# A change to a kernel

A Trainium2 kernel in raw Bass. Each change is traced through the code before it is run; then its result is given, and at the end why.

## The inputs

From the reference program:

~~~python
kernel_name = 'mk_gnn_resnorm_d4_gnn_r32_8f9b25'
~~~

The reference program's inputs, by name, type and shape:

~~~text
x: float32 [50000, 128]
src: int32 [25000]
dst: int32 [25000]
edge_attr_16: float32 [25000, 16]
L0_gnn_W_neigh: float32 [256, 128]
L0_gnn_b_neigh: float32 [128]
L1_gnn_W1: float32 [128, 128]
L1_gnn_W2: float32 [128, 128]
L2_gnn_Wl: float32 [512, 128]
L2_gnn_bl: float32 [512]
L2_gnn_Wr: float32 [512, 128]
L2_gnn_br: float32 [512]
L2_gnn_We: float32 [512, 16]
L2_gnn_att: float32 [4, 128]
L2_gnn_conv_bias: float32 [128]
L2_gnn_g1: float32 [128]
L2_gnn_beta1: float32 [128]
L2_gnn_W1: float32 [256, 128]
L2_gnn_b1: float32 [256]
L2_gnn_W2: float32 [128, 256]
L2_gnn_b2: float32 [128]
L2_gnn_g2: float32 [128]
L2_gnn_beta2: float32 [128]
L3_gnn_W1: float32 [128, 128]
L3_gnn_att_src1: float32 [2, 64]
L3_gnn_att_dst1: float32 [2, 64]
L3_gnn_b1: float32 [128]
L3_gnn_Wsk1: float32 [128, 128]
L3_gnn_bsk1: float32 [128]
L3_gnn_W2: float32 [128, 128]
L3_gnn_att_src2: float32 [2, 64]
L3_gnn_att_dst2: float32 [2, 64]
L3_gnn_b2: float32 [128]
L3_gnn_Wsk2: float32 [128, 128]
L3_gnn_bsk2: float32 [128]
~~~

## The kernel

This version passes the check below. Parts that the changes do not touch are left out, as marked.

~~~python
from contextlib import ExitStack
import numpy as np
import concourse.bass as bass
from concourse import mybir
F32, I32, F16, BF16, U16 = mybir.dt.float32, mybir.dt.int32, mybir.dt.float16, mybir.dt.bfloat16, mybir.dt.uint16
ALU, ACT, AX = mybir.AluOpType, mybir.ActivationFunctionType, mybir.AxisListType
P = 128
D = 128
NODES, EDGES = 50000, 25000
GB = 4
BLOCK = P * GB
SLOT = 6
NB = -(-NODES // BLOCK)
NPAD = NB * BLOCK
GC, SLOTS = 7, 4
TURN = GC * SLOTS
J = TURN * -(-EDGES // (P * TURN))
# ... lines 18 to 24 left out
LOW = 256
HIGH = NPAD // LOW
# ... lines 27 to 33 left out
STEPB = 6
WORDS = STEPB + 2
STEPS = -(-(TILES + J - 1) // (HOTS * STEPB)) * HOTS * STEPB
BATCHES = STEPS // STEPB
# ... lines 38 to 45 left out
assert NPAD % LOW == 0 and HIGH <= LOW and J % TURN == 0
assert NPAD % TILE == 0 and TILES % EV == 0 and TILE_TURN % RING == 0 and LAST_TILES % 4 == 0 and LAST_TILES >= FED and EPAD % TILE == 0 and EQ <= P and J == 2 * EQ and STEPS <= 512
class Phase:
# ... lines 49 to 58 left out
    def sb(self, name, shape, dt=F32):
        return self.stack.enter_context(self.nc.sbuf_tensor(f"{self.name}_{name}", shape, dt))
    def ps(self, name, shape, dt=F32):
        return self.stack.enter_context(self.nc.psum_tensor(f"{self.name}_{name}", shape, dt))
    def sem(self, name):
        s = self.nc.alloc_semaphore(f"{self.name}_{name}")
        self.sems.append(s)
        return s
    def __enter__(self):
        return self
    def __exit__(self, *e):
        if e[0] is None:
# ... lines 71 to 75 left out
def slot_sems(ph, name, slots=SLOT):
# ... lines 77 to 81 left out
def order_sem(ph, name, per_turn=1):
# ... lines 83 to 88 left out
def done(engine, sems, turn, s, per_turn=1):
# ... lines 90 to 93 left out
def free(engine, sems, turn, s, per_turn=1):
    if sems.order:
        assert sems.base == SLOT * per_turn
        engine.wait_ge(sems[s], (turn * SLOT + s + 1) * per_turn)
        return
    assert sems.base == 1
    engine.wait_ge(sems[s], turn * per_turn + 1)
def bank_free(engine, sems, turn, s, per_turn=1, banks=1):
# ... lines 102 to 111 left out
def constants(nc, keep, stack):
    def sb(name, shape, dt=F32):
        return stack.enter_context(nc.sbuf_tensor(name, shape, dt))
    keep.ident, keep.ones = sb("ident", [P, P]), sb("ones", [P, P])
    keep.ident_h, keep.ones_h = sb("ident_h", [P, P], F16), sb("ones_h", [P, P], F16)
    keep.tri_h, keep.iota_h = sb("tri_h", [P, P], F16), sb("iota_h", [P, LOW], F16)
# ... lines 118 to 121 left out
    with Phase(nc, "const") as ph:
        node_i, from_one_i, chunk_i = ph.sb("node_i", [P, TILE], I32), ph.sb("from_one_i", [P, STEPS], I32), ph.sb("chunk_i", [P, 2], I32)
        iota_i, filled, iota_done = ph.sb("iota_i", [P, LOW], I32), ph.sem("filled"), ph.sem("iota_done")
        shaped = ph.sem("shaped")
        with nc.Block() as block:
            @block.gpsimd
            def _(pool):
# ... lines 129 to 131 left out
                pool.iota(iota_i[:, :], [[1, LOW]], base=0, channel_multiplier=0).then_inc(iota_done, 1)
# ... lines 133 to 155 left out
def sort_pass(nc, keep, name, words, digits, high, load, target):
    with Phase(nc, name, freed="written") as ph:
# ... lines 158 to 162 left out
        place = ph.sb("place", [P, SLOTS, GC])
        place_i = ph.sb("place_i", [P, SLOTS, GC], I32)
# ... lines 165 to 181 left out
        placed, go = ph.sem("placed"), ph.sem("go")
        scattered, written = slot_sems(ph, "scattered", SLOTS), slot_sems(ph, "written", SLOTS)
        with nc.Block() as block:
# ... lines 185 to 192 left out
            def _(dve):
# ... lines 194 to 202 left out
                op, by = (ALU.logical_shift_right, LOW.bit_length() - 1) if high else (ALU.bitwise_and, LOW - 1)
# ... lines 204 to 227 left out
                with dve.Fori(0, TURNS) as turn:
                    for s in range(SLOTS):
                        hot(turn, s, digs2_ready, hot2_ready)
                        dve.wait_ge(hot2_ready, turn * SLOTS + s + 1)
                        for k in range(GC):
                            c = s * GC + k
                            dve.wait_ge(run_ready, turn * TURN + c + 1)
                            dve.tensor_tensor_reduce(junk[:, c % 4, :], onehot[:, s, k, :], run_ps[c % 4][:, 0:digits],
                                                     1.0, 0.0, ALU.mult, ALU.add, place[:, s, k:k + 1]).then_inc(ranked, 1)
                        free(dve, written, turn, s)
                        dve.wait_ge(ranked, turn * TURN + (s + 1) * GC + 4)
                        dve.tensor_copy(place_i[:, s, :], place[:, s, :]).then_inc(placed, 1)
                        dve.tensor_copy(pay_s[:, s, :, :], pay[:, bass.ds(turn * TURN + s * GC, GC), :]).then_inc(placed, 1)
# ... lines 241 to 272 left out
            def _(pool):
                with pool.Fori(0, TURNS) as turn:
                    for s in range(SLOTS):
                        pool.wait_ge(placed, turn * (2 * SLOTS) + 2 * s + 2)
                        pool.sem_inc(go, 1)
                        for k in range(GC):
                            pool.indirect_dma_start(
                                out=target, out_offset=bass.IndirectOffsetOnAxis(ap=place_i[:, s, k:k + 1], axis=0),
# ... lines 281 to 283 left out
def load_edges(nc, src, dst, attr):
    def load(block, ph, pay, loaded):
        ends = ph.sb("ends", [P, 2, J], I32)
        ends_in = ph.sem("ends_in")
        n = 16 if attr is not None else 0
        @block.sync
        def _(sp):
            keys = (dst, src) if attr is not None else (src, dst)
            for i, a in enumerate(keys):
                sp.dma_start(ends[:, i, :], a.rearrange("(p j) -> p j", p=P)).then_inc(ends_in, 16)
            if attr is not None:
# ... lines 295 to 318 left out
def edge_tables(nc, keep, name, rows, words, stack, full):
    e = Edges()
    def sb(n, shape, dt=F32):
        return stack.enter_context(nc.sbuf_tensor(f"{name}_{n}", shape, dt))
# ... lines 323 to 339 left out
        ph = more.enter_context(Phase(nc, name + "t"))
        pay, key = ph.sb("pay", [P, J, words]), ph.sb("key", [P, J])
        after, before = ph.sb("after", [P, 1]), ph.sb("before", [P, 1])
# ... lines 343 to 445 left out
class Places:
    def __init__(self, engine, sem, first):
        self.engine, self.sem, self.first, self.n = engine, sem, first, 0
# ... lines 449 to 452 left out
    def wait(self, place):
        self.engine.wait_ge(self.sem, self.first + place)
# ... lines 455 to 464 left out
def attention_sum(nc, keep, name, e, agg, rows, weight, tail):
    groups = J // GC
    with Phase(nc, name) as ph:
        fixed, carry_ps = ph.sb("fixed", [P, ROW]), ph.ps("carry_ps", [P, 512])
        weighed, added, summed = ph.sem("weighed"), ph.sem("added"), ph.sem("summed")
# ... lines 470 to 472 left out
        with nc.Block() as block:
            @block.gpsimd
            def _(pool):
# ... lines 476 to 478 left out
                for g in range(groups):
                    pool.wait_ge(summed, g + 1)
# ... lines 481 to 490 left out
            def _(dve):
                dve.memset(fixed[:, :], 0.0).then_inc(cleared, 1)
                dve.tensor_copy(rows[:, :, D:ROW], tail[:, :, :].rearrange("p w j -> p j w")).then_inc(tailed, 1)
                for g in range(groups):
# ... lines 495 to 507 left out
                    dve.sem_inc(summed, 1)
# ... lines 509 to 512 left out
            def _(pe):
                pe.wait_ge(summed, groups)
                pe.matmul(carry_ps[:, 0:D], e.carry[:, :], rows[:, J - 1, 0:D], start=True, stop=True).then_inc(carried, 1)
def edge_sum(nc, keep, name, e, agg, prepare):
    out_width = agg.shape[1]
    with Phase(nc, name, freed="written") as ph:
# ... lines 519 to 523 left out
        step, summed = ph.sem("step"), ph.sem("summed")
        carried, fix_in, fix_done, fix_out = ph.sem("carried"), ph.sem("fix_in"), ph.sem("fix_done"), ph.sem("fix_out")
        with nc.Block() as block:
# ... lines 527 to 534 left out
            def _(pool):
                bound = pool.to_reg(NPAD - 1)
                pool.wait_ge(cleared, 2)
                for g in range(J // GC):
                    pool.wait_ge(summed, g + 1)
# ... lines 540 to 548 left out
            def _(dve):
# ... lines 550 to 553 left out
                for turn in range(TURNS):
                    count = Places(dve, step, turn * per_turn)
                    for s in range(SLOTS):
# ... lines 557 to 566 left out
                        dve.sem_inc(summed, 1)
                    assert count.n == per_turn
# ... lines 569 to 572 left out
            def _(pe):
                pe.wait_ge(summed, TURNS * SLOTS)
                pe.matmul(carry_ps[:, 0:D], e.carry[:, :], msg[:, SLOTS - 1, GC - 1, 0:D], start=True, stop=True)\
                    .then_inc(carried, 1)
def walk_tables(nc, keep, name, rows, words, stack, kept=None, krel_rows=None):
    e = Edges()
    if krel_rows is not None:
        e.tile_hot = kept.enter_context(nc.sbuf_tensor(f"{name}_tile_hot", [EQ, 2, STEPS], F32))
        e.chunk_hot = kept.enter_context(nc.sbuf_tensor(f"{name}_chunk_hot", [P, len(STEP_BLOCKS), 2, EQ], F32))
    def sb(n, shape, dt=F32):
        return (stack if kept is None else kept).enter_context(nc.sbuf_tensor(f"{name}_{n}", shape, dt))
    e.other_i, e.krel = sb("other_i", [P, J], I32), sb("krel", [P, STEPS])
    e.table, e.close = sb("table", [1, BATCHES, WORDS], I32), sb("close", [1, TILES], I32)
    def lay_out(ph, block, banks, banks_free):
# ... lines 587 to 589 left out
        first, starts, seen = ph.sb("first", [EQ, 2]), ph.sb("starts", [EQ, 2]), ph.sb("seen", [EQ, 2])
        begun, opened = ph.sb("begun", [EQ, 2, STEPS], BF16), ph.sb("opened", [EQ, 2, TILES], BF16)
        chosen, tile_off = ph.sb("chosen", [EQ, 2, STEPS], BF16), ph.sb("tile_off", [P, STEPS])
        chunk_i, tile_i = ph.sb("chunk_i", [1, BATCHES, STEPB], I32), ph.sb("tile_i", [1, BATCHES, STEPB], I32)
        bank_i, four_i = ph.sb("bank_i", [1, BATCHES, STEPB], I32), ph.sb("four_i", [1, BATCHES, STEPB], I32)
        row_i = ph.sb("row_i", [1, BATCHES, STEPB], I32)
# ... lines 596 to 601 left out
        if krel_rows is not None:
# ... lines 603 to 607 left out
        if krel_rows is None:
# ... lines 609 to 612 left out
        def _(act):
            act.wait_ge(turned, 1)
            act.activation(e.other_i[:, :].rearrange("p (q h) -> p h q", h=2), other_ps[:, :, 0:EQ], ACT.Copy)
            if krel_rows is not None:
# ... lines 617 to 624 left out
                    act.dma_start(krel_rows[first:first + n, :], krel_b[0:n, b, :]).then_inc(krel_out, 16)
                act.wait_ge(krel_out, 16 * len(STEP_BLOCKS))
        @block.vector
        def _(dve):
            link = linked(dve, chain)
            dve.wait_ge(loaded, 16)
            link(dve.tensor_copy(key_i[:, :], pay[:, :, 0]))
            link(dve.tensor_scalar(high_i[:, :], key_i[:, :], LOW.bit_length() - 1, None, ALU.logical_shift_right))
            link(dve.tensor_copy(first[:, :], high_i[:, :].rearrange("q (h r) -> q h r", h=2)[:, :, 0]))
            link(dve.memset(first[0:1, 0:1], 0.0))
            link(dve.tensor_tensor(starts[:, :], first[:, :], keep.chunk_no[0:EQ, :], ALU.add))
            link(dve.tensor_scalar(seen[:, :], first[:, :], 1.0, None, ALU.add))
            for h in range(2):
                dve.tensor_scalar(begun[:, h, :], keep.from_one[0:EQ, :], starts[:, h:h + 1], None, ALU.is_ge)\
                    .then_inc(marked, 1)
            for h in range(2):
                dve.tensor_scalar(opened[:, h, :], keep.from_one[0:EQ, 0:TILES], seen[:, h:h + 1], None, ALU.is_ge)\
                    .then_inc(marked, 1)
            link(dve.tensor_scalar(low_i[:, :], key_i[:, :], LOW - 1, None, ALU.bitwise_and))
            dve.tensor_copy(high[:, :], high_i[:, :]).then_inc(marked, 1)
            dve.tensor_copy(low[:, :], low_i[:, :]).then_inc(marked, 1)
            dve.wait_ge(counted, 1)
            for h in range(2):
                dve.tensor_scalar(chosen[:, h, :], begun_ps[0:EQ, 0:STEPS], keep.chunk_no[0:EQ, h:h + 1], None, ALU.is_equal)\
                    .then_inc(picked, 1)
            link(dve.tensor_tensor(tile_off[:, :], begun_ps[:, 0:STEPS], keep.from_one[:, :], ALU.subtract))
            if krel_rows is not None:
                link(dve.tensor_scalar(tile_no[:, :], tile_off[0:EQ, :], -1.0, 1.0, ALU.mult, ALU.add))
                for h in range(2):
                    dve.tensor_scalar(e.tile_hot[:, h, :], tile_no[:, :], keep.chunk_no[0:EQ, h:h + 1], None, ALU.is_equal)
            flat = [a[:, :, :].rearrange("o b k -> o (b k)") for a in (chunk_i, tile_i)]
            link(dve.tensor_scalar(flat[0], begun_ps[0:1, 0:STEPS], -1.0, None, ALU.add))
            link(dve.tensor_scalar(flat[1], tile_off[0:1, :], -1.0, None, ALU.mult))
            link(dve.tensor_scalar(bank_i[:, :, :], tile_i[:, :, :], RING - 1, BANK_BIT, ALU.bitwise_and, ALU.logical_shift_left))
            link(dve.tensor_scalar(four_i[:, :, :], chunk_i[:, :, :], 2, None, ALU.logical_shift_right))
            link(dve.tensor_scalar(row_i[:, :, :], chunk_i[:, :, :], ROW, None, ALU.mult))
            dve.tensor_tensor(e.table[:, :, 0:STEPB], row_i[:, :, :], bank_i[:, :, :], ALU.bitwise_or)
            dve.tensor_scalar(e.table[:, :, STEPB], four_i[:, :, STEPB - 1], 1.0, None, ALU.add)
            dve.tensor_scalar(e.table[:, :, STEPB + 1], tile_i[:, :, STEPB - 1], 1.0, None, ALU.add)
            dve.scalar_tensor_tensor(e.close[:, :], opened_ps[0:1, 0:TILES], float(HOTS * STEPB - 1),
                                     keep.from_one[0:1, 0:TILES], ALU.add, ALU.add)
            dve.wait_ge(keyed, 1)
            link(dve.tensor_tensor(tile_off[:, :], tile_off[:, :], high_ps[:, 0:STEPS], ALU.add))
            link(dve.scalar_tensor_tensor(e.krel[:, :], tile_off[:, :], float(TILE), low_ps[:, 0:STEPS], ALU.mult, ALU.add))
            dve.sem_inc(related, 1)
        @block.tensor
        def _(pe):
            banks_free(pe)
            pe.wait_ge(loaded, 16)
            for h in range(2):
                ins = pe.transpose(other_ps[:, h, 0:EQ], pay[:, h * P:(h + 1) * P, 1], keep.ident[0:EQ, 0:EQ])
            ins.then_inc(turned, 1)
            pe.wait_ge(marked, 6)
            for h in range(2):
                pe.matmul(begun_ps[:, 0:STEPS], keep.ones_b[0:EQ, :], begun[:, h, :], start=h == 0, stop=h == 1)
            for h in range(2):
                ins = pe.matmul(opened_ps[:, 0:TILES], keep.ones_b[0:EQ, :], opened[:, h, :], start=h == 0, stop=h == 1)
            ins.then_inc(counted, 1)
            pe.wait_ge(picked, 2)
            for of, to in ((high, high_ps), (low, low_ps)):
                for h in range(2):
                    ins = pe.matmul(to[:, 0:STEPS], of[:, h * P:(h + 1) * P], chosen[:, h, :], start=h == 0, stop=h == 1)
            ins.then_inc(keyed, 1)
            if krel_rows is not None:
                for b, (first, n) in enumerate(STEP_BLOCKS):
                    for h in range(2):
                        ins = pe.matmul(step_ps[0:n, b, h * EQ:(h + 1) * EQ], chosen[:, h, first:first + n],
                                        keep.ident_b[0:EQ, 0:EQ], start=True, stop=True)
                ins.then_inc(step_turned, 1)
                pe.wait_ge(related, 1)
                for b, (first, n) in enumerate(STEP_BLOCKS):
                    ins = pe.transpose(krel_ps[0:n, b, :], e.krel[:, first:first + n], keep.ident[:, :])
                ins.then_inc(krel_turned, 1)
    if krel_rows is not None:
        return e, lambda block, more, banks, banks_free: lay_out(more.enter_context(Phase(nc, name + "w")), block, banks, banks_free)
    with Phase(nc, name + "w") as ph:
        banks = ph.ps("banks", [P, 8, 512])
        with nc.Block() as block:
            lay_out(ph, block, banks, lambda pe: None)
    return e
# ... lines 705 to 712 stand in the diff
        self.pay = stack.enter_context(nc.sbuf_tensor("by_src_pay", [P, J, WS], F32))
        self.place_i = stack.enter_context(nc.sbuf_tensor("by_src_place_i", [P, J], I32))
    def memory(self, keep, ph, total_ps, before_ps):
        digits = HIGH
        self.keep, self.total_ps, self.before_ps = keep, total_ps, before_ps
        self.edges_in, self.key_i = ph.sb("ends", [P, WS, J], I32), ph.sb("key_i", [P, J], I32)
        self.beside, self.dig = ph.sb("beside", [P, digits + J], BF16), ph.sb("dig", [P, J])
        self.adds, self.found = ph.sb("adds", [P, digits + J]), ph.sb("found", [P, FOUND, digits + J], BF16)
        self.hist, self.hist_h = ph.sb("hist", [P, digits]), ph.sb("hist_h", [P, digits], F16)
        self.one_row, self.total, self.place = ph.sb("one_row", [P, digits]), ph.sb("total", [P, digits]), ph.sb("place", [P, J])
        self.base = self.adds[:, 0:digits]
        self.ends_in, self.loaded, self.chain = (ph.sem(n) for n in ("ends_in", "loaded", "chain"))
# ... lines 725 to 730 stand in the diff
    def keep_ends(self, act):
        act.wait_ge(self.ends_in, 16 * WS)
        for i in range(WS):
            act.activation(self.pay[:, :, i], self.edges_in[:, i, :], ACT.Copy).then_inc(self.loaded, 1)
    def find_digits(self, dve):
        digits, keep = HIGH, self.keep
        self.link = linked(dve, self.chain)
        dve.memset(self.one_row[:, :], 1.0)
        dve.memset(self.adds[:, digits:digits + J], 1.0)
        dve.tensor_copy(self.beside[:, 0:digits], keep.iota_h[:, 0:digits])
        dve.wait_ge(self.ends_in, 16 * WS)
        self.link(dve.tensor_scalar(self.key_i[:, :], self.edges_in[:, 0, :], LOW.bit_length() - 1, None, ALU.logical_shift_right))
        dve.tensor_copy(self.dig[:, :], self.key_i[:, :])
        self.link(dve.tensor_copy(self.beside[:, digits:digits + J], self.key_i[:, :]))
    def count_digits(self, dve):
        for d in range(HIGH):
            if d >= FOUND:
                dve.wait_ge(self.counted, d - FOUND + 1)
            dve.tensor_scalar(self.found[:, d % FOUND, 0:J], self.beside[:, HIGH:HIGH + J], float(d), None, ALU.is_equal, ALU.add,
                              accum_out=self.hist[:, d:d + 1]).then_inc(self.counted, 1)
        dve.wait_ge(self.counted, HIGH)
        dve.tensor_copy(self.hist_h[:, :], self.hist[:, :]).then_inc(self.hist_ready, 1)
    def sum_counts(self, pe):
        digits, keep = HIGH, self.keep
        pe.wait_ge(self.hist_ready, 1)
        pe.matmul(self.total_ps, keep.ones_h[:, :], self.hist_h[:, :], start=True, stop=True)
        pe.matmul(self.before_ps, keep.tri_h[:, :], self.hist_h[:, :], start=True, stop=True).then_inc(self.sums_done, 1)
        pe.wait_ge(self.sums_read, 1)
    def find_base(self, dve):
        dve.wait_ge(self.sums_done, 1)
        self.link(dve.tensor_tensor_scan(self.total[:, :], self.one_row[:, :], self.total_ps, 0.0, ALU.mult, ALU.add))
        self.link(dve.tensor_tensor(self.base, self.total[:, :], self.total_ps, ALU.subtract))
        self.link(dve.tensor_tensor(self.base, self.base, self.before_ps, ALU.add))
        dve.sem_inc(self.sums_read, 1)
    def find_places(self, dve, c):
        for k in range(c, c + FEW):
            if k >= FOUND:
# ... lines 768 to 776 stand in the diff
def walk(nc, keep, name, e, rows, table, summed, out, start, by_source=None):
    width, fetched = out.shape[1], table.shape[1]
    with Phase(nc, name) as ph:
        hot = ph.sb("hot", [P, HOTS, STEPB, TILE])
        ev = ph.sb("ev", [P, EV, 2, width])
        bank = ph.ps("bank", [P, RING * 512])
        got = [ph.sem(f"got{n}") for n in range(7)]
        ready, hot_ready, steps_done = ph.sem("ready"), ph.sem("hot_ready"), ph.sem("steps_done")
        begun, taken, cleared = ph.sem("begun"), ph.sem("taken"), ph.sem("cleared")
        stored = [ph.sem(f"stored{k}") for k in range(EV)]
        start.memory(ph)
        if by_source is not None:
            by_source.memory(keep, ph, bank[:, 0:HIGH], bank[:, 512:512 + HIGH])
        with nc.Block() as block:
            @block.gpsimd
            def _(pool):
                def landed(g):
                    pool.wait_ge(got[g % 7], 64 * (g // 7 + 1))
                    pool.sem_inc(ready, 1)
                for g in range(J // 4):
                    for c in range(4 * g, 4 * g + 4):
                        pool.indirect_dma_start(out=rows[:, c, 0:fetched], out_offset=None, in_=table,
                                                in_offset=bass.IndirectOffsetOnAxis(ap=e.other_i[:, c:c + 1], axis=0))\
                            .then_inc(got[g % 7], 16)
                    if g >= 2:
# ... lines 802 to 807 stand in the diff
                def make_hots(turn, s):
                    dve.wait_ge(steps_done, turn * (HOTS * STEPB) + (s + 1) * STEPB)
                    for k in range(STEPB):
                        ins = dve.tensor_scalar(hot[:, s, k, :], keep.node_of[:, :],
                                                e.krel[:, bass.ds(turn * (HOTS * STEPB) + s * STEPB + k, 1)], None, ALU.is_equal)
                    ins.then_inc(hot_ready, 1)
                if by_source is None:
                    with dve.Fori(0, BATCHES // HOTS) as turn:
                        for s in range(HOTS):
                            make_hots(turn, s)
                    return
                by_source.find_digits(dve)
                by_source.count_digits(dve)
                by_source.find_base(dve)
                for b in range(BATCHES):
# ... lines 823 to 829 stand in the diff
                    by_source.sum_counts(pe)
                for k in range(RING):
                    ins = pe.matmul(bank[:, k * 512:k * 512 + 2 * width], keep.ident_h[:, :],
                                    keep.iota_h[:, 0:1].broadcast_to([P, 2 * width]), start=True, stop=True)
                ins.then_inc(cleared, 1)
                flat, flat_rows = e.table[:, :, :].rearrange("o b w -> o (b w)"), rows[:, :, :].rearrange("p j w -> p (j w)")
                def add_steps(turn, s):
                    why = "walk_tables counts steps, chunks and tiles"
                    word = []
                    for part in range(0, WORDS, HALF_WORDS):
                        word += nc.values_load_multi_w_load_instructions(
                            flat[0:1, bass.ds(turn * (HOTS * WORDS) + s * WORDS + part, HALF_WORDS)],
                            engines=[mybir.EngineType.PE], min_val=0, max_val=(1 << 31) - 1,
                            skip_runtime_bounds_check_because=why)[1]
                    pe.wait_ge(hot_ready, turn * HOTS + s + 1)
                    pe.wait_ge(ready, word[STEPB] & 255)
                    pe.wait_ge(begun, word[STEPB + 1] & 255)
                    for k in range(STEPB):
                        row = nc.s_assert_within(word[k] % (1 << ROW_BITS), 0, (J - 1) * ROW, skip_runtime_bounds_check_because=why)
                        to = nc.s_assert_within(word[k] >> (BANK_BIT - 9), 0, (RING - 1) * 512, skip_runtime_bounds_check_because=why)
                        for h in range(2):
                            ins = pe.matmul(bank[:, bass.ds(to + h * width, summed)], hot[:, s, k, h * P:(h + 1) * P],
                                            flat_rows[:, bass.ds(row, summed)], start=False, stop=False, skip_group_check=True)
                        ins.then_inc(steps_done, 1)
                with pe.Fori(0, BATCHES // HOTS) as turn:
                    for s in range(HOTS):
                        add_steps(turn, s)
            @block.scalar
            def _(act):
                def tile_bank(k):
                    return bank[:, k % RING * 512:k % RING * 512 + 2 * width].rearrange("p (h d) -> p h d", h=2)
                if by_source is not None:
                    by_source.keep_ends(act)
                for k in range(EV):
                    act.sem_inc(stored[k], 16)
                act.sem_inc(taken, 1)
                act.wait_ge(cleared, 1)
                for k in range(RING - 1):
                    start.begin(act, 0, k, tile_bank(k), False).then_inc(begun, 1)
                act.sem_inc(steps_done, HOTS * STEPB)
                def tiles(turn, last):
                    for k in range(LAST_TILES if last else TILE_TURN):
                        if k % 4 == 0:
                            _, v = nc.values_load_multi_w_load_instructions(
                                e.close[0:1, bass.ds(turn * TILE_TURN + k, 4)], engines=[mybir.EngineType.Activation], min_val=0,
                                max_val=(1 << 31) - 1, skip_runtime_bounds_check_because="walk_tables counts steps")
                        act.wait_ge(stored[k % EV], turn * (16 * TILE_TURN // EV) + 16 * (k // EV + 1))
                        act.wait_ge(steps_done, v[k % 4] & 511)
                        start.take(act, k, ev[:, k % EV, :, :], tile_bank(k)).then_inc(taken, 1)
                        act.wait_ge(taken, turn * TILE_TURN + k + 1)
                        start.begin(act, turn, k + RING - 1, tile_bank(k + RING - 1), last).then_inc(begun, 1)
                with act.Fori(0, TILE_TURNS) as turn:
                    tiles(turn, False)
                tiles(TILE_TURNS, True)
            @block.sync
            def _(sp):
                if by_source is not None:
                    by_source.load(sp)
                for k in range(FED):
                    start.load(sp, 0, k)
                def tiles(turn, last):
                    for k in range(LAST_TILES if last else TILE_TURN):
                        sp.wait_ge(taken, turn * TILE_TURN + k + 2)
                        sp.dma_start(tile_rows(out, turn, k), ev[:, k % EV, :, :]).then_inc(stored[k % EV], 16)
                        if not last or k + FED < LAST_TILES:
                            start.load(sp, turn, k + FED)
                with sp.Fori(0, TILE_TURNS) as turn:
                    tiles(turn, False)
                tiles(TILE_TURNS, True)
                for k in range(EV):
                    sp.wait_ge(stored[k], 16 * (TILES // EV + 1))
class FromZero:
    DEGREES = (1.0, 1.0), (11.0 / 9.0, 2.0 / 9.0), (0.0, 1.0), (0.0, 0.0)
    def __init__(self, width):
        self.width = width
    def memory(self, ph):
        self.zeros, self.zeroed = ph.sb("zeros", [P, 2, self.width]), ph.sem("zeroed")
    def prepare(self, dve, rows):
        dve.memset(self.zeros[:, :, 0:D], 0.0).then_inc(self.zeroed, 1)
        for i, (first, each) in enumerate(self.DEGREES):
# ... lines 910 to 1010 left out
def after(engine, sem, turn, place, lag, per_turn):
    n = turn * per_turn + place + 1 - lag
# ... lines 1013 to 1016 left out
        self.engine, self.sem, self.first, self.per_turn, self.n = engine, sem, turn * per_turn, per_turn, 0
# ... lines 1018 to 1024 left out
FULL_TURNS = NB // SLOT
def every_block(sp, load):
# ... lines 1027 to 1030 left out
    for s in range(NB % SLOT):
        load(FULL_TURNS, s, FULL_TURNS + 1)
def last_turn(s):
    return (NB - 1 - s) // SLOT
# ... lines 1035 to 1054 left out
    st(pool.tensor_tensor(shift, mv[:, :, 0], rstd, ALU.mult))
    st.wait()
    pool.tensor_tensor(shift, shift, keep.minus_one[:, :], ALU.mult).then_inc(done, 1)
SHIFT_STEPS = 3
def norm_act(act, r, rstd, shift, out):
    for g in range(GB):
        ins = act.activation(out[:, g, 0:D], r[:, g, :], ACT.Identity, bias=shift[:, g:g + 1], scale=rstd[:, g:g + 1])
    return ins
def norm_apply(dve, r, mv, rstd, out):
    for g in range(GB):
        ins = dve.tensor_scalar(out[:, g, 0:D], r[:, g, :], mv[:, g, 0:1], rstd[:, g:g + 1], ALU.subtract, ALU.mult)
    return ins
def block_rows(a, turn, s):
    blocks = a.rearrange("(b p g) d -> b p g d", p=P, g=GB)
    return blocks[turn * SLOT + s] if isinstance(turn, int) else blocks[bass.ds(turn * SLOT + s, 1)].squeeze(0)
def block_turned(a, turn, s):
    return a[turn * SLOT + s] if isinstance(turn, int) else a[bass.ds(turn * SLOT + s, 1)].squeeze(0)
def pipeline(engine, *stages, per_turn=SLOT, total=NB, written_out=False):
    most = max(lag for lag, _ in stages)
    first = most // per_turn + 1
    def steps(turn, peeled):
        for s in range(per_turn):
            for lag, fn in stages:
                if not peeled or 0 <= turn * per_turn + s - lag < total:
                    fn(turn + (s - lag) // per_turn, (s - lag) % per_turn)
    for turn in range(first):
        steps(turn, True)
    if written_out:
        for turn in range(first, total // per_turn):
            steps(turn, False)
    else:
        with engine.Fori(first, total // per_turn) as turn:
            steps(turn, False)
    for turn in range(total // per_turn, -(-(total + most) // per_turn)):
        steps(turn, True)
def node_sage(nc, keep, x_turned, agg, w, bias, y1, by_source):
    with Phase(nc, "n0", freed="turned added stored y_ready x1_ready inverted sums_ready") as ph:
        wa, wb, b, b_rest = ph.sb("wa", [P, D]), ph.sb("wb", [P, D]), ph.sb("b", [1, D]), ph.sb("b_rest", [1, D])
        bias_part, bias_parts = [ph.sb(f"bias_part{i}", [1, D], BF16) for i in range(3)], ph.sb("bias_parts", [3, GB, D], BF16)
        ag = ph.sb("ag", [P, SLOT, GB, ROW])
        shift, q, rq = ph.sb("shift", [P, SLOT, GB]), ph.sb("q", [P, SLOT, 2, GB]), ph.sb("rq", [P, SLOT, 2, GB])
        meaned, inverted, mean_steps = slot_sems(ph, "meaned"), slot_sems(ph, "inverted"), ph.sem("mean_steps")
        o = ph.sb("o", [P, SLOT, GB, ROW])
        xt, at = ph.sb("xt", [P, SLOT, GB, P]), ph.sb("at", [P, SLOT, GB, P])
        stats, mv, rstd = ph.sb("stats", [P, SLOT, GB, 6]), ph.sb("mv", [P, SLOT, GB, 2]), ph.sb("rstd", [P, SLOT, GB])
        at_ps = [ph.ps(f"at_ps{q}", [P, GB, P]) for q in range(BANKS)]
        y_ps = [ph.ps(f"y_ps{q}", [P, GB, D]) for q in range(YBANKS)]
        w_ready = ph.sem("w_ready")
        chain, parts_split, parts_in = ph.sem("chain"), ph.sem("parts_split"), ph.sem("parts_in")
        weights, added = ph.sem("weights"), slot_sems(ph, "added")
        x_in, ag_in = slot_sems(ph, "x_in"), slot_sems(ph, "ag_in")
        stored = slot_sems(ph, "stored")
        turned, moved, y_ready, x1_ready, steps = (
            slot_sems(ph, "turned"), slot_sems(ph, "moved"), slot_sems(ph, "y_ready"), slot_sems(ph, "x1_ready"), ph.sem("steps"))
        sums_ready, rstd_ready, cleared, norm_step = (
            slot_sems(ph, "sums_ready"), slot_sems(ph, "rstd_ready"), ph.sem("cleared"), ph.sem("norm_step"))
        rooted, root = slot_sems(ph, "rooted"), ph.sb("root", [P, SLOT, GB])
        sorted_in = [ph.sem(f"sorted_in{n}") for n in range(8)]
        with nc.Block() as block:
            @block.sync
            def _(sp):
                sp.dma_start(wa[:, :], w[0:D, :]).then_inc(weights, 16)
                sp.dma_start(wb[:, :], w[D:2 * D, :]).then_inc(weights, 16)
                sp.dma_start(b[:, :], bias.unsqueeze(0)).then_inc(weights, 16)
                sp.wait_ge(parts_split, 1)
                for i in range(3):
                    for g in range(GB):
                        sp.dma_start(bias_parts[i:i + 1, g, :], bias_part[i][:, :]).then_inc(parts_in, 16)
                def load(turn, s, used):
                    sp.wait_ge(turned[s], used)
                    sp.wait_ge(added[s], used)
                    sp.dma_start(ag[:, s], block_rows(agg, turn, s)).then_inc(ag_in[s], 16)
                    sp.wait_ge(y_ready[s], used)
                    sp.dma_start(xt[:, s], block_turned(x_turned, turn, s)).then_inc(x_in[s], 16)
                every_block(sp, load)
            @block.gpsimd
            def _(pool):
                pool.wait_ge(cleared, 1)
                def factor(turn, s):
                    done(pool, ag_in, turn, s, 16)
# ... lines 1135 to 1149 stand in the diff
                pe.wait_ge(w_ready, 1)
                pe.wait_ge(parts_in, 16 * 3 * GB)
                def turn_over(turn, s):
                    done(pe, meaned, turn, s)
                    bank_free(pe, moved, turn, s, 1, BANKS)
                    for g in range(GB):
                        ins = pe.transpose(at_ps[s % BANKS][:, g, :], ag[:, s, g, 0:D], keep.ident[:, :])
                    ins.then_inc(turned[s], 1)
                def product(turn, s):
                    done(pe, x_in, turn, s, 16)
                    done(pe, moved, turn, s)
                    bank_free(pe, x1_ready, turn, s, 1, YBANKS)
                    pe.matmul(y_ps[s % YBANKS][:, :, :], keep.ones_b[0:3, :], bias_parts[:, :, :], start=True, stop=False, skip_group_check=True)
                    for g in range(GB):
                        pe.matmul(y_ps[s % YBANKS][:, g, :], xt[:, s, g, :], wa[:, :], start=False, stop=False, skip_group_check=True)
                        ins = pe.matmul(y_ps[s % YBANKS][:, g, :], at[:, s, g, :], wb[:, :], start=False, stop=g == GB - 1,
                                        skip_group_check=True)
                    ins.then_inc(y_ready[s], 1)
                pipeline(pe, (2, turn_over), (3, product))
            @block.scalar
            def _(act):
                ph.free_slots(act)
                act.wait_ge(cleared, 1)
                def apply(turn, s):
                    done(act, rstd_ready, turn, s)
                    free(act, stored, turn, s, 16)
                    done(act, meaned, turn, s)
                    act.activation(o[:, s, :, D], rq[:, s, 0, :], ACT.Copy)
                    act.activation(o[:, s, :, D + 2], rq[:, s, 0, :], ACT.Copy, scale=81.0).then_inc(inverted[s], 1)
                    norm_act(act, y_ps[s % YBANKS], rstd[:, s], shift[:, s], o[:, s]).then_inc(x1_ready[s], 1)
                def take_root(turn, s):
                    done(act, sums_ready, turn, s)
                    act.activation(root[:, s, :], mv[:, s, :, 1], ACT.Sqrt).then_inc(rooted[s], 1)
                def store(turn, s):
                    done(act, x1_ready, turn, s)
                    done(act, added, turn, s)
                    act.dma_start(block_rows(y1, turn, s), o[:, s]).then_inc(stored[s], 16)
                def move(turn, s):
                    done(act, turned, turn, s)
                    free(act, y_ready, turn, s)
                    act.activation(at[:, s], at_ps[s % BANKS][:, :, :], ACT.Copy).then_inc(moved[s], 1)
                pipeline(act, (2, move), (4, take_root), (5, apply), (5, store))
                for s in range(SLOT):
                    done(act, stored, last_turn(s), s, 16)
            @block.vector
            def _(dve):
                dve.memset(o[:, :, :, :], 0.0).then_inc(cleared, 1)
                dve.wait_ge(cleared, 1)
                link = linked(dve, chain)
                dve.wait_ge(weights, 48)
                link(dve.tensor_tensor(wa[:, :], wa[:, :], keep.ident[:, :], ALU.add))
                split_bf16(dve, link, b[:, :], b_rest[:, :], [p[:, :] for p in bias_part])
                dve.sem_inc(parts_split, 1)
                dve.sem_inc(w_ready, 1)
                def sums(turn, s):
                    st = Steps(dve, steps, turn * SLOT + s, NORM_STEPS + GB)
                    done(dve, y_ready, turn, s)
                    for g in range(GB):
                        ins = dve.bn_stats(stats[:, s, g, :], y_ps[s % YBANKS][:, g, :])
                    st(ins)
                    st.wait()
                    dve.sem_inc(steps, 1)
                    st.n += 1
                    for g in range(GB):
                        st(dve.bn_aggr(mv[:, s, g, :], stats[:, s, g, :]))
                    st.wait()
                    dve.scalar_tensor_tensor(mv[:, s, :, 1], mv[:, s, :, 1], LN_EPS, q[:, s, 0, :], ALU.add, ALU.mult).then_inc(sums_ready[s], 1)
                def mean(turn, s):
                    st = Steps(dve, mean_steps, turn * SLOT + s, 2)
                    done(dve, ag_in, turn, s, 16)
                    free(dve, sums_ready, turn, s)
                    free(dve, inverted, turn, s)
                    st(dve.tensor_scalar(q[:, s], ag[:, s, :, D:ROW:2].rearrange("p g i -> p i g"), 1.0, None, ALU.max))
                    st.wait()
                    st(dve.reciprocal(rq[:, s], q[:, s]))
                    st.wait()
                    dve.tensor_tensor(ag[:, s, :, 0:D], ag[:, s, :, 0:D], rq[:, s, 1, :].unsqueeze(2).broadcast_to([P, GB, D]),
                                      ALU.mult).then_inc(meaned[s], 1)
                def invert(turn, s):
                    st = Steps(dve, norm_step, turn * SLOT + s, 1)
# ... lines 1230 to 1360 left out
def gatv2_weights(nc, keep, stack, w, edges, att):
    g = Keep()
    def sb(name, shape, dt=F32):
        return stack.enter_context(nc.sbuf_tensor(f"gat2_{name}", shape, dt))
    g.wl, g.wr, g.att = sb("wl", [P, HD]), sb("wr", [P, HD]), sb("att", [P, HD])
    g.edge, g.bl_parts = sb("edge", [PARTS_IN, HD], BF16), sb("bl_parts", [3, HD], BF16)
    def lay_out(block, more):
        ph = more.enter_context(Phase(nc, "g2w"))
# ... lines 1369 to 1372 left out
        loaded, chain, summed, edge_in, spread = (ph.sem("loaded"), ph.sem("chain"), ph.sem("summed"), ph.sem("edge_in"),
# ... lines 1374 to 1384 left out
        def rest():
            @block.sync
            def _(sp):
                sp.wait_ge(summed, 1)
# ... lines 1389 to 1397 left out
            def _(dve):
# ... lines 1399 to 1406 left out
                dve.sem_inc(summed, 1)
        return rest
    return g, lay_out
def gatv2_logits(nc, keep, e, g, x, xt, logits, conv_bias, agg):
    with Phase(nc, "lg", freed="turned") as ph:
# ... lines 1412 to 1428 left out
        with nc.Block() as block:
            @block.sync
            def _(sp):
# ... lines 1432 to 1434 left out
                with sp.Fori(0, NB) as b:
                    sp.dma_start(agg.rearrange("(b p g) d -> b p g d", p=P, g=GB)[bass.ds(b, 1)].squeeze(0), no_edges[:, :, :])\
                        .then_inc(begun, 16)
                sp.wait_ge(begun, 16 * NB)
# ... lines 1439 to 1523 left out
def softmax(nc, keep, e, heads, logits, out, name, make_logits=None, top=None, total=None):
    with Phase(nc, name) as ph:
# ... lines 1526 to 1528 left out
        top = top if top is not None else red[:, :, :]
        with nc.Block() as block:
            @block.vector
            def _(dve):
                link = linked(dve, chain)
                if make_logits is not None:
# ... lines 1535 to 1539 left out
                sums = total if total is not None else red[:, :, :]
                key_reduce(dve, link, keep, e, "sum", heads, out, sums, *mem, 2)
                if total is None:
# ... lines 1543 to 1561 left out
def gat_edges(nc, keep, name, e, on_dst, krel_rows, h, a_nodes, a_edges, agg):
    with ExitStack() as stack:
        def sb(n, shape):
            return stack.enter_context(nc.sbuf_tensor(f"{name}_{n}", shape, F32))
        rows, a_dst = sb("rows", [P, J, ROW]), sb("a_dst", [P, GAT_HEADS, J])
        with Phase(nc, name + "g") as ph:
# ... lines 1568 to 1578 left out
            summed, in_order, stored, a_in = (ph.sem(n) for n in ("summed", "in_order", "stored", "a_in"))
            slices = STEPS // SLICE
            with nc.Block() as block:
# ... lines 1582 to 1642 left out
                def _(pe):
# ... lines 1644 to 1673 left out
                    ins.then_inc(summed, 1)
                @block.scalar
                def _(act):
# ... lines 1677 to 1680 left out
                    act.wait_ge(summed, 1)
# ... lines 1682 to 2090 left out
def edge_shares(nc, keep, name, e, on_dst, krel_rows, h, a_nodes, values_edges, shares_edges, rows, share):
# ... lines 2092 to 2096 left out
    with ExitStack() as stack:
        vals = stack.enter_context(nc.sbuf_tensor(f"{name}_vals", [P, values, J], F32))
        with Phase(nc, name + "g") as ph:
# ... lines 2100 to 2111 left out
            summed, in_order, stored, vals_in = (ph.sem(n) for n in ("summed", "in_order", "stored", "vals_in"))
            with nc.Block() as block:
# ... lines 2114 to 2181 left out
                def _(pe):
# ... lines 2183 to 2212 left out
                    for v in range(values - 1, -1, -1):
                        if v == GAT_HEADS - 1:
                            ins.then_inc(summed, 1)
# ... lines 2216 to 2223 left out
                    ins.then_inc(summed, 1)
                @block.scalar
                def _(act):
# ... lines 2227 to 2230 left out
                    for i, first in enumerate((GAT_HEADS, 0)):
                        act.wait_ge(summed, i + 1)
# ... lines 2233 to 2297 left out
def upto(engine, sem, turn, s, lag=0, per_block=1):
# ... lines 2299 to 2305 left out
def walk_last(nc, keep, e, rows, share, s4, h4, out):
    with Phase(nc, "n4") as ph:
# ... lines 2308 to 2322 left out
        def run(engine, *stages):
            pipeline(engine, *stages, per_turn=LAST_TURN, total=NB)
        with nc.Block() as block:
# ... lines 2326 to 2335 left out
            def _(pe):
# ... lines 2337 to 2341 left out
                with pe.Fori(0, BATCHES // HOTS) as turn:
# ... lines 2343 to 2377 left out
            def _(act):
# ... lines 2379 to 2384 left out
                def begin_past(turn, s):
                    if isinstance(turn, int) and turn * LAST_TURN + s >= NB - PAST:
# ... lines 2387 to 2442 left out
def lay_out_sorted(nc, keep, src, dst, attr, target, descents):
    with Phase(nc, "fd") as ph:
# ... lines 2445 to 2449 left out
        loaded, chain, counted, summed, preset = (ph.sem(n) for n in ("loaded", "chain", "counted", "summed", "preset"))
        view = dst.rearrange("(p j) -> p j", p=P)
        with nc.Block() as block, nc.allow_non_contiguous_dma(reason="the first edge of each partition"):
# ... lines 2453 to 2460 left out
            def _(dve):
# ... lines 2462 to 2467 left out
                dve.wait_ge(summed, 1)
                link(dve.tensor_copy(descents[:, :], total_ps[:, :]))
            @block.tensor
            def _(pe):
                pe.wait_ge(counted, 1)
                pe.matmul(total_ps[:, :], keep.ones[:, :], count[:, :], start=True, stop=True).then_inc(summed, 1)
# ... lines 2474 to 2486 left out
def gnn(nc, x, x_turned, src, dst, attr, sage, gcn, gat2, gat, out):
# ... lines 2488 to 2497 left out
    with ExitStack() as stack:
# ... lines 2499 to 2503 left out
        with nc.If(unsorted > 0):
            sort_pass(nc, keep, "d1", WD, LOW, False, load_edges(nc, src, dst, attr), by_dst[0])
            sort_pass(nc, keep, "d2", WD, HIGH, True, load_sorted(by_dst[0]), by_dst[1])
        to_dst, lay_out_edges = edge_tables(nc, keep, "e", by_dst[1], WD, stack, True)
        with ExitStack() as walk_stack:
# ... lines 2509 to 2514 left out
            with ExitStack() as source_stack:
                by_source = BySource(nc, source_stack, src, dst, by_src)
                with nc.sbuf_tensor("x_rows", [P, J, ROW], F32) as rows:
                    walk(nc, keep, "e0", on_dst, rows, x, ROW, agg_dst, FromZero(ROW), by_source)
                node_sage(nc, keep, x_turned, agg_dst, sage["W"], sage["b"], y1, by_source)
            on_src = walk_tables(nc, keep, "s", by_src, WS, walk_stack)
            with nc.sbuf_tensor("y_rows", [P, J, ROW], F32) as rows:
# ... lines 2522 to 2531 left out
        with nc.sbuf_tensor("h_rows", [P, J, ROW], F32) as rows, nc.sbuf_tensor("share", [P, GAT_HEADS, J], F32) as share:
            edge_shares(nc, keep, "e4", to_dst, on_dst, krel_rows, h4, a4, values_edges, shares_edges, rows, share)
            walk_last(nc, keep, on_dst, rows, share, s4, h4, out)
def kernel(**inputs):
# ... lines 2536 to 2550 left out
    x, x_turned = take("x", rows), take("x_turned", rows.reshape(NB, P, GB, D).transpose(0, 3, 2, 1))
# ... lines 2552 to 2563 left out
~~~

## The check

Each version is built for the chip and then run in the instruction-level simulator with its race detector on. The run must end, and the outputs must be finite and agree with the reference within bounds. A version can fail by a data race, a semaphore race, a deadlock, NaN or inf, wrong values, a read of memory that it has not written, or a refusal by the build. The simulator fills memory that was never written with NaN and refuses most reads of bytes that still belong to an earlier tile.

## Change 1, to the kernel above

~~~diff
--- before.py
+++ after.py
@@ -705,8 +705,9 @@
 def tile_rows(a, turn, k):
     return a.rearrange("(b p h) d -> b p h d", p=P, h=2)[bass.ds(turn * TILE_TURN + k, 1)].squeeze(0)
 FEW, FOUND = 4, 4
+EARLY = 56
 PLACES_FROM = 2
-assert HIGH <= LOW and J % FEW == 0 and PLACES_FROM + J // FEW <= BATCHES
+assert EARLY % 8 == 0 and 2 * (J - EARLY) <= 3 * NB and HIGH <= LOW and J % FEW == 0 and PLACES_FROM + J // FEW <= BATCHES
 class BySource:
     def __init__(self, nc, stack, src, dst, target):
         self.ends, self.target = (src, dst), target
@@ -725,6 +726,7 @@
         self.hist_ready, self.sums_done, self.sums_read, self.placed = (
             ph.sem(n) for n in ("hist_ready", "sums_done", "sums_read", "placed"))
         self.counted, self.summed = ph.sem("counted"), ph.sem("summed")
+        self.put = [ph.sem(f"put{n}") for n in range(8)]
     def load(self, sp):
         for i, a in enumerate(self.ends):
             sp.dma_start(self.edges_in[:, i, :], a.rearrange("(p j) -> p j", p=P)).then_inc(self.ends_in, 16)
@@ -768,9 +770,18 @@
                 dve.wait_ge(self.summed, k - FOUND + 1)
             dve.scalar_tensor_tensor(self.found[:, k % FOUND, 0:HIGH + k], self.beside[:, 0:HIGH + k], self.dig[:, k:k + 1],
                                      self.adds[:, 0:HIGH + k], ALU.is_equal, ALU.mult, accum_out=self.place[:, k:k + 1])                .then_inc(self.summed, 1)
-    def keep_places(self, dve):
-        dve.wait_ge(self.summed, J)
-        dve.tensor_copy(self.place_i[:, :], self.place[:, :]).then_inc(self.placed, 1)
+        if c + FEW in (EARLY, J):
+            first = 0 if c + FEW == EARLY else EARLY
+            dve.wait_ge(self.summed, c + FEW)
+            dve.tensor_copy(self.place_i[:, first:c + FEW], self.place[:, first:c + FEW]).then_inc(self.placed, 1)
+    def scatter_early(self, pool):
+        pool.wait_ge(self.placed, 1)
+        for c in range(EARLY):
+            if c >= 8:
+                pool.wait_ge(self.put[c % 8], 16 * (c // 8))
+            self.scatter(pool, c, self.put[c % 8])
+        for n in range(8):
+            pool.wait_ge(self.put[n], 16 * EARLY // 8)
     def scatter(self, pool, c, landed):
         return pool.indirect_dma_start(out=self.target, out_offset=bass.IndirectOffsetOnAxis(ap=self.place_i[:, c:c + 1], axis=0),
                                        in_=self.pay[:, c, :], in_offset=None).then_inc(landed, 16)
@@ -802,6 +813,8 @@
                         landed(g - 2)
                 landed(J // 4 - 2)
                 landed(J // 4 - 1)
+                if by_source is not None:
+                    by_source.scatter_early(pool)
             @block.vector
             def _(dve):
                 start.prepare(dve, rows)
@@ -823,7 +836,6 @@
                     make_hots(b // HOTS, b % HOTS)
                     if 0 <= b - PLACES_FROM < J // FEW:
                         by_source.find_places(dve, (b - PLACES_FROM) * FEW)
-                by_source.keep_places(dve)
             @block.tensor
             def _(pe):
                 if by_source is not None:
@@ -1135,15 +1147,14 @@
                     free(pool, stored, turn, s, 16)
                     pool.tensor_tensor(o[:, s, :, D + 1], ag[:, s, :, D + 1], ag[:, s, :, D], ALU.mult).then_inc(added[s], 1)
                 def sort(turn, s):
-                    for i in range(2):
-                        k = (turn * SLOT + s) * 2 + i
-                        c = k
-                        if k >= 8 and c - 8 < J:
+                    n = turn * SLOT + s
+                    for k in range(3 * n // 2, 3 * (n + 1) // 2):
+                        if 8 <= k < J - EARLY + 8:
                             pool.wait_ge(sorted_in[k % 8], 16 * (k // 8))
-                        if c < J:
-                            by_source.scatter(pool, c, sorted_in[k % 8])
+                        if k < J - EARLY:
+                            by_source.scatter(pool, EARLY + k, sorted_in[k % 8])
                 pipeline(pool, (2, factor), (0, sort), written_out=True)
-                for k in range(NB * 2, J + 8):
+                for k in range(3 * NB // 2, J - EARLY + 8):
                     pool.wait_ge(sorted_in[k % 8], 16 * (k // 8))
             @block.tensor
             def _(pe):
~~~

### Trace

1. The hunks, in order.
 - Constants: `EARLY = 56` and a longer assert.
 - `memory`: eight new semaphores `put0..put7` in the walk's phase.
 - `find_places`/`keep_places`: the single float-to-int copy into `place_i` is split into columns 0:56 and 56:J. Each part increments `placed`. `scatter_early` is new and scatters 56 columns to `target`.
 - Pool stream of `walk`: calls `scatter_early` after the last `landed`.
 - Vector stream of `walk`: the `keep_places` call goes.
 - `node_sage` `sort` and its tail: `k` now counts 140 columns at 3 per 2 blocks, and column `EARLY + k` is scattered on `sorted_in[k % 8]`.

2. Constants. NB = ceil(50000/512) = 98 and NPAD = 50176. J = 28*ceil(25000/3584) = 28*7 = 196, and HIGH = 50176/256 = 196. The assert has 56 % 8 = 0 and 2*(196-56) = 280 <= 3*98 = 294. J//FEW = 49, so PLACES_FROM + 49 = 51. STEPS is at least 391, so BATCHES is at least 66. All terms hold.

3. Does the split copy fire exactly twice, with finished inputs? `find_places` gets c = 0, 4, ..., 192. `c + FEW in (EARLY, J)` is true at c = 52 (b = 15) and c = 192 (b = 50). At c = 52, `dve.wait_ge(self.summed, c + FEW)` is a wait for 56. The stream has by then issued k = 0..55, each with one increment, so 56 is met only when all of them are done. The copy takes `place[:, 0:56]`. At c = 192 the wait is 196 and the copy takes 56:196. Together they cover every column once. The Trainium skill's Vector engine page warns that back-to-back Vector instructions do not make a read after write safe without a semaphore; this wait supplies it. Closed.

4. Do the copies clash with neighbours on the same engine? After the first copy, k = 56 writes `place[:, 56:57]` and `found[:, 0]`; the copy touches `place[:, 0:56]`. The bytes are disjoint, and the `found` slot wait of `k - FOUND + 1` is unchanged. The second copy writes `place_i` columns 56.. while Pool's transfers may read columns 0..55 as offsets, which is also disjoint. Removing `keep_places` takes away its wait on J and one increment of `placed`; both are replaced by the c = 192 branch.

5. `placed`: Pool waits for 1, and only the Vector engine increments it, first after columns 0:56 and second after the rest. Value 1 can only mean the first copy, and value 2 includes it. The second increment has no waiter, but the only printed wait on this semaphore is the one for 1. No ambiguous wait.

6. Who writes `pay` before `scatter_early` reads it? `in_=self.pay[:, c, :]` is written by Scalar in `keep_ends`, with `.then_inc(self.loaded, 1)`. No printed line waits on `loaded`. Formerly the scatter ran in the next phase, behind the end of the block; now it runs inside the same block. Is this a race between Scalar's write and Pool's DMA read? Pool's only direct ordering is `placed` >= 1 from Vector, and Vector's digits come from `edges_in`, not from `pay`. So any order must come through the walk's own waits.

7. Following that chain: Scalar runs `keep_ends`, then `start.begin(...).then_inc(begun, 1)`, then `act.sem_inc(steps_done, HOTS * STEPB)`. The plain `sem_inc` alone would not do: the PSUM page of the Trainium skill says a sequencer increment can fire while engine work is in flight. The increment of `begun` is attached to an engine instruction behind the two `pay` activations in Scalar's queue, which the same page calls strict FIFO. `norm_act` followed by one increment on its last instruction also has that form.

8. Does Vector depend on `begun` before the first copy? Before c = 52, `make_hots` for b = 15 waits on `steps_done` >= 96 (turn*HOTS*6 + (s+1)*6 = 16*6). Scalar gives HOTS*6 of these; the rest come from PE matmuls. So at least one PE step must have completed if HOTS < 16. HOTS is on a line left out. `hot` takes HOTS*6*256*4 = 6144*HOTS bytes per partition, so HOTS = 16 would be 98304. `x_rows` is 196*ROW*4, over 100352 bytes since ROW > 128. With `ev`, `node_of`, `pay`, `krel` and the live edge tables beside them, a value of 16 is implausible.

9. That PE step waited on `pe.wait_ge(begun, word[STEPB + 1] & 255)`. The word is `tile_i[..., 5] + 1`, between 1 and 6 in the first batch, so at least one `begin` had completed, behind the `pay` writes. The order is: `pay` writes, `begun`, PE matmul, `steps_done`, Vector's b = 15, `placed`, Pool's scatter. The suspicion of step 6 closes on `pe.wait_ge(begun, ...)` followed by `dve.wait_ge(steps_done, ...)`.

10. Can Pool's new wait form a cycle? `scatter_early` comes after `landed(J // 4 - 1)`, so all 49 `ready` increments are issued before it. PE and Vector need only `ready` from Pool and nothing from `put`. Vector therefore reaches b = 15 and frees Pool. No cycle.

11. `put` counts. c = 0..7 go without a wait. c = 8 waits `put[0]` >= 16, and c = 55 waits `put[7]` >= 96 with six earlier increments (7, 15, ..., 47). At the end each semaphore has 7 transfers, and the final wait is 16*56//8 = 112 = 7*16. One transfer per semaphore is in flight, so the DMA page's warning about two transfers sharing a count does not apply. All have landed before the phase ends.

12. Destination. `target` is `by_src`, reached through `place_i`, whose values come from the same histogram and prefix as before and are distinct per edge. The walk's other DRAM traffic is `table` (x), `out` (`agg_dst`) and the ends. The printed reader of `by_src`, `walk_tables(nc, keep, "s", by_src, ...)`, comes after `node_sage`. Operands of the scatter are unchanged, and Pool may issue an indirect DMA.

13. `sort` trips. n = 0 gives k = 0; n = 1 gives 1, 2; n = 2 gives 3; n = 50 gives 75, 76; n = 97 gives 145, 146. `written_out=True` keeps `turn` a Python int, and the peeled final turn 16 admits only n = 96, 97. Scatters happen for k < 140, columns 56..195, each once. k = 8 waits `sorted_in[0]` >= 16. The tail `range(147, 148)` gives k = 147.

14. Final counts. k = 140 waits `sorted_in[4]` >= 272; transfers 4, 12, ..., 132 number 17, giving 272. k = 144 waits `sorted_in[0]` >= 288; transfers 0, ..., 136 number 18. k = 147 waits `sorted_in[3]` >= 288; transfers 3, ..., 139 number 18. The guard `8 <= k < 148` covers 140..146 in the loop and the tail covers 147. Every transfer is awaited, none beyond its count. The later columns of `place_i` were written in the walk's block, which ends before `node_sage` begins.

15. Resources: no SBUF or PSUM growth, eight semaphores in a phase with few of its own. The full tally depends on lines left out.

16. Weighing: no failing step was found. The riskiest new access is the early DMA read of `pay` without a wait on `loaded`; it is ordered through `begun` and `steps_done`, given HOTS below 16. The forecast is that the version passes.

Verdict before the run: it passes the check (chance of passing: 85 in 100).

### Result

The version passed the check. It also gave the right result on a Trainium2 chip.

## Why change 1 passed

A near version deadlocked:

~~~text
DeadlockException: Deadlock detected!
simulate(): machine quiescent with 5 timeline(s) still parked — deadlock:
  The program has branches, so an instruction said to be still to come may never run.
  Core 0: PL is stuck at I-8211 (UnconditionalBranch): n0_sorted_in3 (Sem190) is 288 and must be >= 304. Everything found on this core that adds to it has run; PL I-7059 (DMACopy, kernel.py:786) is the last in program order.
[cut]
~~~

From that version to this one:

~~~diff
--- before.py
+++ after.py
@@ -706,7 +706,7 @@
     return a.rearrange("(b p h) d -> b p h d", p=P, h=2)[bass.ds(turn * TILE_TURN + k, 1)].squeeze(0)
 FEW, FOUND = 4, 4
-EARLY = 48
+EARLY = 56
 PLACES_FROM = 2
-assert EARLY % 8 == 0 and 2 * (J - EARLY) // 3 + 1 <= NB + 1 and HIGH <= LOW and J % FEW == 0 and PLACES_FROM + J // FEW <= BATCHES
+assert EARLY % 8 == 0 and 2 * (J - EARLY) <= 3 * NB and HIGH <= LOW and J % FEW == 0 and PLACES_FROM + J // FEW <= BATCHES
 class BySource:
     def __init__(self, nc, stack, src, dst, target):
~~~

The easiest place to break is the tail of the `node_sage` sort. The loop range `3 * n // 2` to `3 * (n + 1) // 2` over NB = 98 blocks ends at k = 146, so at most 147 columns can be scattered there. The tail only waits. With `EARLY = 56`, J - EARLY = 140. All 140 scatters are issued in the loop, and the largest tail wait, k = 147, asks `sorted_in[3]` for 288, which its 18 transfers (k = 3 to 139) supply.

The line that guards this is the assert term `2 * (J - EARLY) <= 3 * NB`: 280 <= 294.

In the near version `EARLY = 48` leaves 148 columns. Its looser term, `2 * (J - EARLY) // 3 + 1 <= NB + 1`, gives 99 <= 99 and lets that through. k = 147 is then never scattered, while the tail reaches k = 155 and asks `sorted_in[3]` for 16 * 19 = 304. Only the same 18 transfers exist, giving 288. The message prints exactly this: `n0_sorted_in3 (Sem190) is 288 and must be >= 304`, with everything that adds to it already run. The new term would reject 48, since 296 > 294 (not run).

The rule, that a wait needs as many increments issued as it counts, follows from the code and the message.

The trace in hindsight. The forecast was right. Steps 13 and 14 decided it, by comparing the 140 scatters with the loop's end at 146 and counting each tail wait.

Step 13 is false in "n = 50 gives 75, 76": `range(75, 76)` gives 75 only, and 76 belongs to n = 51.

Step 15 is false in "a phase with few of its own": the printed walk and `BySource` lines already allocate 22 besides the new eight, plus EV `stored` ones and `zeroed`.

Step 8 rested on a guess that HOTS is below 16, and step 7 on the left-out body of `start.begin`. The pass fits the ordering of the `pay` reads but does not show the HOTS value; the simulator reported no race there.

To carry over. When software-pipelined DMA issues are re-divided between a loop and an earlier phase, compare the count to issue with the loop's exact last index, and count the transfers behind each trailing wait; an assert with floor division and slack can admit one too many.
